# Two gated cross-attention layers, each followed by a routed mixture of experts

A Trainium2 kernel in raw Bass, and a series of changes to it. Each change is traced through the code, then its result is given.

The kernel normalises tokens, runs multi-head cross-attention over 32 batches, a routed expert layer, a second cross-attention over 16 pairs of batches, and a second routed expert layer. TensorE does the matmuls and transposes into the PSUM tensors `ps_s`, `ps_t`, `ps_o` and `ps_m`, while ScalarE and VectorE share the work of evacuating them, exponentials run on ScalarE, and maxima and residual updates run on VectorE. GpSimd prepares queries, low halves and row sums, and SyncE issues the loads and stores. Each engine runs its own instruction stream, with loops peeled at the first trip (those over batches and pairs at the last trip too) and buffers alternating between two slots. Order across engines comes from semaphores, and inside the loops their counts grow with the batch, pair, tile or chunk index.

## The inputs

The reference program's inputs, by name, type and shape:

~~~text
x: float32 [32, 56, 128]
ctx_1024: float32 [32, 1500, 128]
fside_1x16xSxS2_0: float32 [1, 16, 56, 1500]
g_xattn: float32 [2]
g_ffn: float32 [2]
L0_xattn_w_out: float32 [128, 128]
L0_ffn_router_w: float32 [128, 8]
L0_ffn_router_b: float32 [8]
L0_ffn_W1: float32 [8, 128, 64]
L0_ffn_b1: float32 [8, 64]
L0_ffn_W2: float32 [8, 64, 128]
L0_ffn_b2: float32 [8, 128]
L1_xattn_scale_factor: float32 []
L1_ffn_W_router: float32 [128, 8]
L1_ffn_b_router: float32 [8]
L1_ffn_W1: float32 [8, 128, 512]
L1_ffn_b1: float32 [8, 512]
L1_ffn_W2: float32 [8, 512, 128]
L1_ffn_b2: float32 [8, 128]
~~~

## The kernel

This version passes the check below. Parts that the changes do not touch are left out, as marked.

~~~python
from contextlib import ExitStack
import concourse.bass as bass
from concourse import mybir
ACT = mybir.ActivationFunctionType
ALU = mybir.AluOpType
AX = mybir.AxisListType
F32 = mybir.dt.float32
F16 = mybir.dt.float16
P = 128
B, S, D, S2 = 32, 56, 128, 1500
H = 16
HD = D // H
T = B * S
ROWS = H * S
TILES = ROWS // P
KP = 125
KC = S2 // KP
TH = 3
KT = S2 // TH
CT = KC // TH
KE = KP + 1
KTE = CT * KE
GH = 4
NG = H // GH
GR = GH * S
GD = GH * HD
TERMS = 3
STACKED = 16 * TERMS * NG
ST = TERMS * GD
TT = T // P
NQ = 4
TQ = T // NQ
E = 8
F0, F1 = 64, 512
EPS = 1e-5
BANK = 512
HALF = 64
SCALE0 = HD ** -0.5
ROUTE_EXP = 13
ROUTE_STEPS = 18
def pieces(t):
    out, r = [], t * P
    while r < (t + 1) * P:
        g = r // GR
        n = min((g + 1) * GR, (t + 1) * P) - r
        at = r - t * P
        if n < P:
            n = 64 if n >= 64 and at % 64 == 0 else 32
        out.append((g, r, n))
        r += n
    return out
def flamingo(nc, x, ctx_, bias, g_xattn, g_ffn, w_out, r_w0, r_b0, w1_0, b1_0, w2_0, b2_0, scale1,
             r_w1, r_b1, w1_1, b1_1, w2_1, b2_1, ident, ident16, diag4, diag4h, row_q, row_head,
             sel0, sel1, mean_w, rank, out):
    with ExitStack() as stack:
        def sb(name, shape, dt=F32):
            return stack.enter_context(nc.sbuf_tensor(name, shape, dt))
        def sem(name):
            return stack.enter_context(nc.semaphore(name))
# ... lines 60 to 123 left out
        ps_s = stack.enter_context(nc.psum_tensor("ps_s", [P, TH, BANK], F32))
        ps_t = stack.enter_context(nc.psum_tensor("ps_t", [P, TH, BANK], F32))
        ps_o = stack.enter_context(nc.psum_tensor("ps_o", [P, BANK], F32))
        ps_m = stack.enter_context(nc.psum_tensor("ps_m", [P, BANK], F32))
# ... lines 128 to 191 left out
        b2_sum = sem("b2_sum")
        acc_set = sem("acc_set")
        y_done = sem("y_done")
        y_mul = sem("y_mul")
        y_add = sem("y_add")
        mixed1 = sem("mixed1")
        ctx2_in = [[sem(f"ctx2_in{r}{u}") for u in range(2)] for r in range(2)]
        q2_zero = sem("q2_zero")
        q2_done = sem("q2_done")
        t2_raw = sem("t2_raw")
        e2_act = sem("e2_act")
        e2_dve = sem("e2_dve")
        scored2 = sem("scored2")
        negmax2 = sem("negmax2")
        probs2 = sem("probs2")
# ... lines 207 to 229 left out
        CONSTS = 16 * len(consts)
        ctx_v = ctx_.rearrange("b (c p) d -> b p c d", p=KP)
        bias_v = bias.rearrange("a h q k -> (a h q) k").rearrange("(t p) k -> p t k", p=P)
        def kv_third(u, j):
            return kv[0:KP, u, CT * D * j:CT * D * (j + 1)]
        NORM_IN = [(xT_done, NQ), (updated, B), (mixed0, NQ), (updated2, B // 2)]
        def chunk(c):
            return slice(TQ * c, TQ * (c + 1))
        def var_bank(c):
            return (ps_o if c % 2 else ps_m)[:, 0:TQ]
        def norm_tensor(pe, r):
            sem_in, n_in = NORM_IN[r]
            pe.wait_ge(sem_in, n_in)
            def mean(c):
                if c >= 2:
                    pe.wait_ge(ln_cent, NQ * r + c - 1)
                pe.matmul(ps_t[:, c % 2, 0:TQ], mean_sb[:, :], resid[:, chunk(c)], start=True, stop=True).then_inc(ln_mean, 1)
            def variance(c):
                pe.wait_ge(ln_sq, NQ * r + c + 1)
                if c >= 2:
                    pe.wait_ge(ln_std, NQ * r + c - 1)
                pe.matmul(var_bank(c), mean_sb[:, :], sq[:, chunk(c)], start=True, stop=True).then_inc(ln_var, 1)
            mean(0)
            for c in range(NQ):
# ... lines 254 to 256 left out
        def norm_scalar(act, r):
            for c in range(NQ):
                act.wait_ge(ln_cent, NQ * r + c + 1)
                act.activation(sq[:, chunk(c)], normed[:, chunk(c)], ACT.Square).then_inc(ln_sq, 1)
            act.wait_ge(eps_set, 1)
            for c in range(NQ):
                act.wait_ge(ln_var, NQ * r + c + 1)
                act.activation(rstd[:, chunk(c)], var_bank(c), ACT.Sqrt, bias=eps_sb[:, 0:1]).then_inc(ln_std, 1)
        def norm_vector(dve, r):
            for c in range(NQ):
                dve.wait_ge(ln_mean, NQ * r + c + 1)
                dve.tensor_tensor(normed[:, chunk(c)], resid[:, chunk(c)], ps_t[:, c % 2, 0:TQ], ALU.subtract).then_inc(ln_cent, 1)
            for c in range(NQ):
                dve.wait_ge(ln_std, NQ * r + c + 1)
                dve.reciprocal(rstd[:, chunk(c)], rstd[:, chunk(c)]).then_inc(ln_inv, 1)
                dve.wait_ge(ln_inv, NQ * r + c + 1)
                dve.tensor_tensor(normed[:, chunk(c)], normed[:, chunk(c)], rstd[:, chunk(c)], ALU.mult).then_inc(ln_done, 1)
        def four_tiles(i):
            bank = ps_s[:, i // 4, :] if i < 4 * TH else ps_t[:, 0, :]
            return bank[:, P * (i % 4):P * (i % 4 + 1)]
        def route_tensor(pe, layer):
            pe.wait_ge(ln_done, NQ * (2 * layer + 2))
            for i in range(TT):
                last = pe.matmul(ps_o[:, E * i:E * (i + 1)], normed[:, P * i:P * (i + 1)], rw_sb[:, layer, :], start=True, stop=True)
            last.then_inc(logits, 1)
            pe.wait_ge(routed, layer + 1)
            for i in range(TT):
                last = pe.transpose(four_tiles(i)[0:E, :], rt[2][:, i, :], id_sb[:, :])
            last.then_inc(wT_raw, 1)
        def route_scalar(act, layer):
            act.wait_ge(route_step, ROUTE_STEPS * layer + ROUTE_EXP)
            act.activation(rm[:, 3, :], rm[:, 2, :], ACT.Exp).then_inc(route_exp, 1)
        def route_vector(dve, layer):
            step = [ROUTE_STEPS * layer]
            def link(instruction):
                step[0] += 1
                instruction.then_inc(route_step, 1)
                dve.wait_ge(route_step, step[0])
            def per_token(v):
                return v.unsqueeze(2).broadcast_to([P, TT, E])
            def one_hot(dst, src, top):
                link(dve.tensor_reduce(rm[:, top, :], src[:, :, :], axis=AX.X, op=ALU.max))
                link(dve.tensor_tensor(dst[:, :, :], src[:, :, :], per_token(rm[:, top, :]), ALU.is_equal))
                link(dve.tensor_tensor(dst[:, :, :], dst[:, :, :], rank_sb[:, :].unsqueeze(1).broadcast_to([P, TT, E]), ALU.mult))
                link(dve.tensor_reduce(rm[:, 1, :], dst[:, :, :], axis=AX.X, op=ALU.max))
                link(dve.tensor_tensor(dst[:, :, :], dst[:, :, :], per_token(rm[:, 1, :]), ALU.is_equal))
# ... lines 303 to 320 left out
            for c in range(NQ):
                n = min(4 * P, T - 4 * P * c)
                bank = ps_s[:, c, :] if c < TH else ps_t[:, 0, :]
                dve.tensor_copy(wT[:, 4 * P * c:4 * P * c + n], bank[0:E, 0:n]).then_inc(wT_done, 1)
        PAIRS = E // 2
        def y0_bank(c):
            return (ps_o if c % 2 else ps_m)[:, 0:TQ]
        def mixture0_tensor(pe):
            route_tensor(pe, 0)
            pe.wait_ge(wT_done, NQ)
            def output(k):
                c, i = divmod(k, PAIRS)
                if i == 0:
                    if c >= 2:
                        pe.wait_ge(mixed0, c - 1)
                    pe.matmul(y0_bank(c), b2_sb[:, 0, :], wT[:, chunk(c)], start=True, stop=False)
                pe.wait_ge(weighted, k + 1)
                pe.matmul(y0_bank(c), w20_sb[:, i, :], mix[:, 2 + k % 2, :], start=False, stop=i == PAIRS - 1).then_inc(y_part, 1)
            for k in range(NQ * PAIRS):
                c, i = divmod(k, PAIRS)
                if k >= 2:
                    pe.wait_ge(gelu_done, k - 1)
                pe.matmul(ps_s[:, k % 2, 0:TQ], w10_sb[:, 2 * i:2 * i + 2, :].rearrange("p e f -> p (e f)"),
                          normed[:, chunk(c)], start=True, stop=True).then_inc(hidden0, 1)
                if k >= 2:
                    pe.wait_ge(weighted, k - 1)
                pe.matmul(ps_t[:, k % 2, 0:TQ], sel0_sb[:, i, :], wT[:, chunk(c)], start=True, stop=True).then_inc(spread0, 1)
                if k >= 1:
                    output(k - 1)
            output(NQ * PAIRS - 1)
        def mixture0_scalar(act):
            route_scalar(act, 0)
            for k in range(NQ * PAIRS):
                act.wait_ge(hidden0, k + 1)
                if k >= 2:
                    act.wait_ge(weighted, k - 1)
                act.activation(mix[:, k % 2, :], ps_s[:, k % 2, 0:TQ], ACT.Gelu, bias=b10_sb[:, k % PAIRS:k % PAIRS + 1]).then_inc(gelu_done, 1)
        def mixture0_vector(dve):
            route_vector(dve, 0)
            for k in range(NQ * PAIRS):
# ... lines 361 to 366 left out
                if i == PAIRS - 1:
                    dve.wait_ge(y_part, k + 1)
                    dve.scalar_tensor_tensor(out=resid[:, chunk(c)], in0=y0_bank(c), scalar=gates[:, 2:3], in1=resid[:, chunk(c)],
                                             op0=ALU.mult, op1=ALU.add).then_inc(mixed0, 1)
        NP2 = B // 2
        def pairs(eng, pair):
            pair(0, 0, 0)
            with eng.Fori(0, (NP2 - 2) // 2) as i:
                pair(2 * i + 1, 1, i)
                pair(2 * i + 2, 0, i + 1)
            pair(NP2 - 1, 1, NP2 // 2 - 1, last=True)
        def act_before(p):
            return 6 * p + 4
        def dve_before(p):
            return 3 * p + 2
        def turned_before(p):
            return 0 if isinstance(p, int) and p == 0 else 9 * p - 3
        def second_attention_sync(sp):
            def load(p, r):
                for u in range(2):
                    sp.dma_start(kv2[r][u][0:KP, :].rearrange("p (c d) -> p c d", d=D),
                                 ctx_v[bass.ds(2 * p + u, 1), :, :, :].rearrange("a p c d -> p (a c) d")).then_inc(ctx2_in[r][u], 16)
            sp.wait_ge(attended, B)
            load(0, 0)
            for dst, src in ((w11_sb, w1_1.rearrange("e d f -> d e f")),
                             (w21_sb, w2_1.rearrange("e (k p) d -> p e k d", p=P))):
                sp.dma_start(dst, src).then_inc(w1_in, 16)
            def pair(p, r, k, last=False):
                if not last:
                    if not isinstance(p, int) or p > 0:
                        sp.wait_ge(pv2, p)
                        sp.sem_inc(passed, 1)
                    load(p + 1, 1 - r)
            pairs(sp, pair)
            for c in range(NQ):
                n = min(4, TT - 4 * c)
                sp.wait_ge(out_sb, c + 1)
                sp.dma_start(out.rearrange("b s d -> (b s) d")[4 * P * c:4 * P * c + P * n, :].rearrange("(i p) d -> p i d", p=P),
                             xin[:, 4 * c:4 * c + n, :]).then_inc(stored, 16)
            sp.wait_ge(stored, 16 * NQ)
        def second_attention_pool(pool):
            pool.wait_ge(ln_done, NQ * 3)
            pool.memset(q2[:, :, :, :], 0.0).then_inc(q2_zero, 1)
            pool.wait_ge(q2_zero, 1)
            def queries(p, r):
                pool.tensor_tensor(q2[:, r, :, 0:S], normed[:, bass.ds(2 * S * p, 2 * S)].rearrange("p (u q) -> p u q", u=2),
                                   scale_sb[:, 0:1].unsqueeze(2).broadcast_to([P, 2, S]), ALU.mult).then_inc(q2_done, 1)
            queries(0, 0)
            def pair(p, r, k, last=False):
                if not last:
                    if not isinstance(p, int) or p > 0:
                        pool.wait_ge(scored2, p)
                    queries(p + 1, 1 - r)
            pairs(pool, pair)
        def second_attention_scalar(act):
            def keys_out(p, r):
                for u in range(2):
                    for j in range(2):
                        act.wait_ge(t2_raw, turned_before(p) + TH * u + j + 1)
                        act.activation(k2T[:, r, u, KT * j:KT * (j + 1)], ps_t[:, j, 0:KT], ACT.Copy).then_inc(e2_act, 1)
            act.wait_ge(ln_done, NQ * 3)
            keys_out(0, 0)
            def pair(p, r, k, last=False):
                act.wait_ge(negmax2, p + 1)
                act.activation(sc[:, r, :].rearrange("p (j n) -> p j n", j=TH), ps_s[:, :, 0:KT], ACT.Exp, bias=negmax[:, 0:1],
                               accum_out=rowsum[:, 0, 0:1]).then_inc(probs2, 1)
                if not last:
                    keys_out(p + 1, 1 - r)
                for q in range(2):
                    act.wait_ge(t2_raw, 9 * p + (6 if last else 12) + q + 1)
                    act.activation(p2T[0:KP, CT * q:CT * (q + 1), :], ps_t[0:KP, q, :].rearrange("p (c n) -> p c n", n=P),
                                   ACT.Copy).then_inc(e2_act, 1)
            pairs(act, pair)
        def second_attention_vector(dve):
            def keys_out(p, r):
                for u in range(2):
                    dve.wait_ge(t2_raw, turned_before(p) + TH * u + TH)
                    dve.tensor_copy(k2T[:, r, u, 2 * KT:3 * KT], ps_t[:, 2, 0:KT]).then_inc(e2_dve, 1)
            def update(p):
                dve.wait_ge(o2_raw, p + 1)
                r = resid[:, bass.ds(2 * S * p, 2 * S)].rearrange("p (u q) -> p u q", u=2)
                dve.scalar_tensor_tensor(out=r, in0=ps_m[:, 0:P].rearrange("p (u q) -> p u q", u=2)[:, :, 0:S],
                                         scalar=gates[:, 1:2], in1=r, op0=ALU.mult, op1=ALU.add).then_inc(updated2, 1)
            keys_out(0, 0)
            def pair(p, r, k, last=False):
                dve.wait_ge(scored2, p + 1)
                dve.tensor_reduce(negmax[:, 0:1], ps_s[:, :, 0:KT], axis=AX.XY, op=ALU.max, negate=True).then_inc(negmax2, 1)
                if not isinstance(p, int) or p > 0:
                    update(p - 1)
                if not last:
                    keys_out(p + 1, 1 - r)
                dve.wait_ge(t2_raw, 9 * p + (9 if last else 15))
                dve.tensor_copy(p2T[0:KP, 2 * CT:3 * CT, :], ps_t[0:KP, 2, :].rearrange("p (c n) -> p c n", n=P)).then_inc(e2_dve, 1)
                dve.wait_ge(probs2, p + 1)
                dve.reciprocal(r2[:, 0:1], rowsum[:, 0, 0:1]).then_inc(inv2, 1)
                dve.wait_ge(inv2, p + 1)
                dve.wait_ge(pv2, p + 1)
                if not isinstance(p, int) or p > 0:
                    dve.wait_ge(o2_raw, p)
                dve.tensor_scalar(o2[:, :], ps_o[:, 0:D], r2[:, 0:1], None, ALU.mult).then_inc(normal2, 1)
            pairs(dve, pair)
            update(NP2 - 1)
        def second_attention_tensor(pe):
            def keys(p, r, k):
                for u in range(2):
                    pe.wait_ge(ctx2_in[r][u], 16 * (k + 1))
                    for j in range(TH):
                        if not isinstance(p, int) or p > 0:
                            if j < 2:
                                pe.wait_ge(e2_act, act_before(p - 1) - 2 + 2 * u + j + 1)
                            else:
                                pe.wait_ge(e2_dve, dve_before(p - 1) + u)
                        elif u == 1:
                            if j < 2:
                                pe.wait_ge(e2_act, j + 1)
                            else:
                                pe.wait_ge(e2_dve, 1)
                        for c in range(CT):
                            cc = CT * j + c
                            last = pe.transpose(ps_t[:, j, KP * c:KP * (c + 1)], kv2[r][u][0:KP, D * cc:D * (cc + 1)], id_sb[0:KP, 0:KP])
                        last.then_inc(t2_raw, 1)
            def turn_output(p):
                pe.wait_ge(normal2, p + 1)
                if not isinstance(p, int) or p > 0:
                    pe.wait_ge(updated2, p)
                pe.transpose(ps_m[:, 0:P], o2[:, :], id_sb[:, :]).then_inc(o2_raw, 1)
            keys(0, 0, 0)
            def pair(p, r, k, last=False):
                pe.wait_ge(q2_done, p + 1)
                pe.wait_ge(e2_act, act_before(p) - (2 if not isinstance(p, int) or p > 0 else 0))
                pe.wait_ge(e2_dve, dve_before(p))
                if not isinstance(p, int) or p > 0:
                    pe.wait_ge(probs2, p)
                for j in range(TH):
                    for u in range(2):
                        last_mm = pe.matmul(ps_s[HALF * u:HALF * (u + 1), j, 0:KT], q2[:, r, u, :], k2T[:, r, u, KT * j:KT * (j + 1)],
                                            start=True, stop=True)
                last_mm.then_inc(scored2, 1)
                if not isinstance(p, int) or p > 0:
                    turn_output(p - 1)
                if not last:
                    keys(p + 1, 1 - r, k + r)
                pe.wait_ge(probs2, p + 1)
                for q in range(TH):
                    if q < 2:
                        pe.wait_ge(e2_act, act_before(p) + (-2 if last else 2) + q + 1)
                    else:
                        pe.wait_ge(e2_dve, dve_before(p) + (0 if last else 2))
                    for c in range(CT):
                        cc = CT * q + c
                        last_mm = pe.transpose(ps_t[0:KP, q, P * c:P * (c + 1)], sc[:, r, KP * cc:KP * (cc + 1)], id_sb[:, :])
                    last_mm.then_inc(t2_raw, 1)
                pe.wait_ge(e2_act, act_before(p) + (2 if last else 6))
                pe.wait_ge(e2_dve, dve_before(p) + (1 if last else 3))
                if not isinstance(p, int) or p > 0:
                    pe.wait_ge(normal2, p)
                for c in range(KC):
                    for u in range(2):
                        last_mm = pe.matmul(ps_o[HALF * u:HALF * (u + 1), 0:D], p2T[0:KP, c, HALF * u:HALF * (u + 1)],
                                            kv2[r][u][0:KP, D * c:D * (c + 1)], start=c == 0, stop=c == KC - 1)
                last_mm.then_inc(pv2, 1)
            pairs(pe, pair)
            turn_output(NP2 - 1)
        FK = F1 // P
        def chunks(eng, body):
            body(0, first=True)
            with eng.Fori(1, NQ) as c:
                body(c)
        def tokens(c):
            return bass.ds(TQ * c, TQ)
        def hidden_bank(f):
            return (ps_s[:, f, 0:TQ] if f < TH else ps_t[:, 0, 0:TQ])
        def y1_bank(e):
            return (ps_o if e % 2 else ps_m)[:, 0:TQ]
        def mixture1_tensor(pe):
            route_tensor(pe, 1)
            pe.wait_ge(wT_done, 2 * NQ)
            pe.wait_ge(w1_in, 32)
            def output(k, e, f):
                if f == 0 and (not isinstance(k, int) or k >= 2):
                    pe.wait_ge(y_mul, k - 1)
                pe.wait_ge(hid_dve if f % 2 else hid_act, FK // 2 * k + f // 2 + 1)
                last = pe.matmul(y1_bank(e), w21_sb[:, e, f, :], mix[:, FK * (e % 2) + f, :], start=f == 0, stop=f == FK - 1)
                if f == FK - 1:
                    last.then_inc(y_done, 1)
            def body(c, first=False):
                for e in range(E):
                    k = E * c + e
                    start = first and e == 0
                    for f in range(FK):
                        if not start:
                            pe.wait_ge(hid_dve if f % 2 else hid_act, FK // 2 * (k - 1) + f // 2 + 1)
                        pe.matmul(hidden_bank(f), w11_sb[:, e, P * f:P * (f + 1)], normed[:, tokens(c)], start=True, stop=True).then_inc(hidden1, 1)
                        if not start:
                            output(k - 1, (e - 1) % E, f)
                    if not start:
                        pe.wait_ge(spread_out, k)
                        pe.sem_inc(passed, 1)
                    pe.matmul(ps_t[:, 1, 0:TQ], sel1_sb[:, e, :], wT[:, tokens(c)], start=True, stop=True).then_inc(spread1, 1)
                    if e == 0:
                        if not first:
                            pe.wait_ge(acc_set, c)
                            pe.sem_inc(passed, 1)
                        pe.matmul(ps_t[:, 2, 0:TQ], b2_sb[:, 1, :], wT[:, tokens(c)], start=True, stop=True).then_inc(b2_sum, 1)
            chunks(pe, body)
            for f in range(FK):
                output(E * NQ - 1, E - 1, f)
            pe.wait_ge(mixed1, NQ)
            for i in range(TT):
                last = pe.transpose(four_tiles(i), resid[:, P * i:P * (i + 1)], id_sb[:, :])
                if i % 4 == 3 or i == TT - 1:
                    last.then_inc(out_raw, 1)
        def mixture1_scalar(act):
            route_scalar(act, 1)
            def body(c, first=False):
                for e in range(E):
                    k = E * c + e
                    for f in range(0, FK, 2):
                        act.wait_ge(hidden1, FK * k + f + 1)
                        if not isinstance(k, int) or k >= 2:
                            act.wait_ge(y_done, k - 1)
                        act.activation(mix[:, FK * (e % 2) + f, :], hidden_bank(f), ACT.Relu, bias=b11_sb[:, e, f:f + 1]).then_inc(hid_act, 1)
                    act.wait_ge(spread1, k + 1)
                    if not isinstance(k, int) or k >= 2:
                        act.wait_ge(y_mul, k - 1)
                    act.activation(mix[:, 2 * FK + e % 2, :], ps_t[:, 1, 0:TQ], ACT.Copy).then_inc(spread_out, 1)
            chunks(act, body)
        def mixture1_vector(dve):
            route_vector(dve, 1)
            prod, total = mix[:, 2 * FK + 2, :], mix[:, 2 * FK + 3, :]
            def weigh(k, e):
                dve.wait_ge(y_done, k + 1)
                dve.wait_ge(spread_out, k + 1)
                if not isinstance(k, int) or k >= 1:
                    dve.wait_ge(y_add, k)
                dve.tensor_tensor(prod, y1_bank(e), mix[:, 2 * FK + e % 2, :], ALU.mult).then_inc(y_mul, 1)
                dve.wait_ge(y_mul, k + 1)
                dve.tensor_tensor(total, total, prod, ALU.add).then_inc(y_add, 1)
            def finish(c):
                dve.wait_ge(y_add, E * (c + 1))
                r = resid[:, tokens(c)]
                dve.scalar_tensor_tensor(out=r, in0=total, scalar=gates[:, 3:4], in1=r, op0=ALU.mult, op1=ALU.add).then_inc(mixed1, 1)
            def body(c, first=False):
                for e in range(E):
                    k = E * c + e
# ... lines 612 to 635 left out
        def batches(eng, batch):
            batch(0, 0, first=True)
            with eng.Fori(0, (B - 2) // 2) as i:
                batch(2 * i + 1, 1)
                batch(2 * i + 2, 0)
            batch(B - 1, 1, last=True)
        @block.sync
        def _(sp):
            sp.dma_start(xin, x.rearrange("b s d -> (b s) d").rearrange("(i p) d -> p i d", p=P)).then_inc(x_in, 16)
            for dst, src in consts:
                sp.dma_start(dst, src).then_inc(consts_in, 16)
            def load_ctx(b, u, j):
                sp.dma_start(kv_third(u, j).rearrange("p (c d) -> p c d", d=D),
                             ctx_v[bass.ds(b, 1), :, CT * j:CT * (j + 1), :].rearrange("a p c d -> p (a c) d")
                             ).then_inc(ctx_in[j], 16)
            def stack_keys(b, u, j, first=False):
                sp.wait_ge(kt_done, TH * b + j + 1)
                if not first:
                    sp.sem_inc(passed, 1)
                    sp.wait_ge(scored, TH * TILES * (b - 1))
                for term, half in enumerate((0, 0, 1)):
                    for g in range(NG):
                        sp.dma_start(kst[GD * term:GD * (term + 1), u, KTE * (TH * g + j):KTE * (TH * g + j + 1)],
                                     kT16[GD * g:GD * (g + 1), half, KTE * j:KTE * (j + 1)]).then_inc(kst_in[j], 16)
            for j in range(TH):
                load_ctx(0, 0, j)
            sp.dma_start(bias_sb[:, :, :], bias_v).then_inc(bias_in, 16)
            for term, (half, ready) in enumerate(((h16, q_high), (l16, q_low), (h16, q_high))):
                sp.wait_ge(ready, 1)
                for g in range(NG):
                    sp.dma_start(qst[GD * term:GD * (term + 1), g, :], half[GD * g:GD * (g + 1), :]).then_inc(qst_in, 16)
            for j in range(TH):
                stack_keys(0, 0, j, first=True)
            def batch(b, u, first=False, last=False):
                if not last:
                    for j in range(TH):
                        if not first:
                            sp.wait_ge(pv_part, TH * (b - 1) + j + 1)
                            sp.sem_inc(passed, 1)
                        load_ctx(b + 1, 1 - u, j)
                    for j in range(TH):
                        stack_keys(b + 1, 1 - u, j, first=first)
            batches(sp, batch)
            second_attention_sync(sp)
        @block.gpsimd
        def _(pool):
            pool.wait_ge(consts_in, CONSTS)
            pool.wait_ge(ln_done, NQ)
            pool.wait_ge(q_high, 1)
            pool.tensor_tensor(l16, normed[:, :], h16, ALU.subtract).then_inc(q_low, 1)
            def low(b, u, j, first=False):
                pool.wait_ge(k_high, TH * b + j + 1)
                s = slice(CT * D * j, CT * D * (j + 1))
                pool.tensor_tensor(k16[0:KP, 1, s], kv_third(u, j), k16[0:KP, 0, s], ALU.subtract).then_inc(k_low, 1)
            def queries(b, u, first=False):
                if not first:
                    pool.wait_ge(scored, TH * TILES * (b - 1))
                for g in range(NG):
                    dst = qbd[0:ST, u, GR * g:GR * (g + 1)].rearrange("p (h q) -> p h q", h=GH)
                    q = qst[0:ST, g, bass.ds(S * b, S)].unsqueeze(1).broadcast_to([ST, GH, S])
                    m = diag4h_sb[0:ST, :].unsqueeze(2).broadcast_to([ST, GH, S])
                    done = pool.tensor_tensor(dst, q, m, ALU.mult)
                done.then_inc(q_ready, 1)
            def row_sums(b, u, first=False):
                pool.wait_ge(probs, TILES * (b + 1))
                if not first:
                    pool.wait_ge(attended, b)
                pool.sem_inc(passed, 1)
                pool.tensor_copy(rs16[:, 0, :], rowsum[:, u, :]).then_inc(rs_part, 1)
                pool.wait_ge(rs_part, 2 * b + 1)
                pool.tensor_tensor(rs16[:, 1, :], rowsum[:, u, :], rs16[:, 0, :], ALU.subtract).then_inc(rs_part, 1)
                pool.wait_ge(rs_part, 2 * b + 2)
                for half in range(2):
                    r = rs16[:, half, :].unsqueeze(2).broadcast_to([P, TILES, S])
                    done = pool.tensor_tensor(rsel[:, half, :, :], rowq_sb[:, :, :], r, ALU.mult)
                done.then_inc(rsel_done, 1)
            for j in range(TH):
                low(0, 0, j, first=True)
            pool.wait_ge(qst_in, STACKED)
            queries(0, 0, first=True)
            def batch(b, u, first=False, last=False):
                if not last:
                    queries(b + 1, 1 - u, first=first)
                    for j in range(TH):
                        low(b + 1, 1 - u, j)
                row_sums(b, u, first=first)
# ... lines 722 to 724 left out
        def _(act):
            act.wait_ge(consts_in, CONSTS)
            act.activation(gates[:, :], gates_in[:, :], ACT.Tanh).then_inc(gates_done, 1)
            norm_scalar(act, 0)
            act.wait_ge(ln_done, NQ)
            act.activation(h16, normed[:, :], ACT.Copy).then_inc(q_high, 1)
            def evacuate(b, n, t):
                for q in range(2):
                    act.wait_ge(t_raw, TH * n + q + 1)
                    dst = ptT[0:KP, :].rearrange("p (c r) -> p c r", r=ROWS)
                    act.activation(dst[:, CT * q:CT * (q + 1), P * t:P * (t + 1)],
                                   ps_t[0:KP, q, :].rearrange("p (c r) -> p c r", r=P), ACT.Copy).then_inc(t_act, 1)
            def exponent(n, s, t, u):
                act.wait_ge(negmaxed, n + 1)
                act.activation(sc[:, s, :], sc[:, s, :], ACT.Exp, bias=negmax[:, s:s + 1],
                               accum_out=rowsum[:, u, t:t + 1]).then_inc(probs, 1)
            def batch(b, u, first=False, last=False):
                for t in range(TILES):
                    n = TILES * b + t
                    if not (first and t == 0):
                        evacuate(b, n - 1, (t - 1) % TILES)
                    if t == TILES - 1 and not (first or last):
                        act.wait_ge(rsel_done, b)
                    exponent(n, (u + t) % 2, t, u)
            batches(act, batch)
            evacuate(B - 1, TILES * B - 1, TILES - 1)
            norm_scalar(act, 1)
            mixture0_scalar(act)
            norm_scalar(act, 2)
# ... lines 754 to 757 left out
        def _(dve):
# ... lines 759 to 767 left out
            def high(b, u, j):
                dve.wait_ge(ctx_in[j], 16 * (b + 1))
                if not isinstance(b, int) or b > 0:
                    dve.wait_ge(kt_raw, TH * (b - 1) + j + 1)
                s = slice(CT * D * j, CT * D * (j + 1))
                dve.tensor_copy(k16[0:KP, 0, s], kv_third(u, j)).then_inc(k_high, 1)
            def keys_out(b, j):
                dve.wait_ge(kt_raw, TH * b + j + 1)
                if not isinstance(b, int) or b > 0:
                    dve.wait_ge(kst_in[j], STACKED * b)
                dve.tensor_copy(kT16[:, :, KTE * j:KTE * (j + 1)], ps_kt[:, :, 0:KTE]).then_inc(kt_done, 1)
            def bias_max(n, s, t):
                for j in range(TH):
                    dve.wait_ge(scored, TH * n + j + 1)
                    if j == 0 and (not isinstance(n, int) or n >= 2):
                        dve.wait_ge(t_raw, TH * (n - 1))
                    dve.sem_inc(passed, 1)
                    dve.tensor_tensor_reduce(
                        out=sc[:, s, KT * j:KT * (j + 1)], in0=ps_s[:, j, 0:KT], in1=bias_sb[:, t, KT * j:KT * (j + 1)],
                        scale=SCALE0, scalar=-3.0e38, op0=ALU.add, op1=ALU.max,
                        accum_out=mx[:, s, j:j + 1]).then_inc(biased, 1)
                dve.wait_ge(biased, TH * (n + 1))
                dve.tensor_reduce(negmax[:, s:s + 1], mx[:, s, :], axis=AX.X, op=ALU.max,
                                  negate=True).then_inc(negmaxed, 1)
            def evacuate(n, t):
                dve.wait_ge(t_raw, TH * (n + 1))
                dst = ptT[0:KP, :].rearrange("p (c r) -> p c r", r=ROWS)
                dve.tensor_copy(dst[:, 2 * CT:3 * CT, P * t:P * (t + 1)],
                                ps_t[0:KP, 2, :].rearrange("p (c r) -> p c r", r=P)).then_inc(t_dve, 1)
            def combine(b):
                dve.wait_ge(attended, b + 1)
                if not isinstance(b, int) or b > 0:
                    dve.wait_ge(projected, b)
                m = diag4_sb[:, :].unsqueeze(2).broadcast_to([P, GH, S])
                dve.tensor_tensor(o_mask[:, :, :], pv_acc.rearrange("p (h q) -> p h q", h=GH), m, ALU.mult).then_inc(comb_step, 1)
                dve.reciprocal(r_inv[:, :], r_acc).then_inc(comb_step, 1)
                dve.wait_ge(comb_step, 3 * b + 1)
                dve.tensor_reduce(o_sum[:, :], o_mask[:, :, :].rearrange("p h q -> p q h"), axis=AX.X, op=ALU.add
                                  ).then_inc(comb_step, 1)
                dve.wait_ge(comb_step, 3 * b + 3)
                dve.tensor_tensor(comb[:, :], o_sum[:, :], r_inv[:, :], ALU.mult).then_inc(combined, 1)
            def update(b):
                dve.wait_ge(projected, b + 1)
                r = resid[:, bass.ds(S * b, S)]
                dve.scalar_tensor_tensor(out=r, in0=ps_m[:, 0:S], scalar=gates[:, 0:1], in1=r,
                                         op0=ALU.mult, op1=ALU.add).then_inc(updated, 1)
            dve.wait_ge(qst_in, STACKED)
            dve.memset(k16[96:P, :, :], 0.0).then_inc(k_zero, 1)
            dve.wait_ge(k_zero, 1)
            for j in range(TH):
                high(0, 0, j)
            for j in range(TH):
                keys_out(0, j)
            dve.wait_ge(bias_in, 16)
            dve.wait_ge(gates_done, 1)
            def batch(b, u, first=False, last=False):
                for t in range(TILES):
                    n = TILES * b + t
                    bias_max(n, (u + t) % 2, t)
                    if not (first and t == 0):
                        evacuate(n - 1, (t - 1) % TILES)
                    if not first and t == 1:
                        combine(b - 1)
                    if not first and t == 2:
                        update(b - 1)
                    if not last and 2 <= t <= 4:
                        high(b + 1, 1 - u, t - 2)
                    if not last and 3 <= t <= 5:
                        keys_out(b + 1, t - 3)
# ... lines 837 to 847 left out
        def _(pe):
            pe.wait_ge(consts_in, CONSTS)
            pe.wait_ge(x_in, 16)
            for i in range(TT):
                c = i // 4
# ... lines 853 to 858 left out
            norm_tensor(pe, 0)
            def keys(b, j):
                pe.wait_ge(k_low, TH * b + j + 1)
                if isinstance(b, int) and b == 0:
                    if j > 0:
                        pe.wait_ge(kt_done, j)
                else:
                    pe.wait_ge(kt_done, TH * b + j)
                if j == 0 and (not isinstance(b, int) or b > 1):
                    pe.wait_ge(updated, b - 1)
                for half in range(2):
                    for c in range(CT):
                        cc = CT * j + c
                        last = pe.transpose(ps_kt[:, half, KE * c:KE * (c + 1)],
                                            k16[0:KE, half, D * cc:D * (cc + 1)], id16_sb[0:KE, 0:KE])
                last.then_inc(kt_raw, 1)
# ... lines 875 to 888 left out
            def transposes(n, s):
                pe.wait_ge(probs, n + 1)
                for q in range(TH):
                    if not isinstance(n, int) or n > 0:
                        if q < 2:
                            pe.wait_ge(t_act, 2 * (n - 1) + q + 1)
                        else:
                            pe.wait_ge(t_dve, n)
                    for c in range(CT):
                        cc = CT * q + c
                        last = pe.transpose(ps_t[0:KP, q, P * c:P * (c + 1)], sc[:, s, KP * cc:KP * (cc + 1)], id_sb[:, :])
                    last.then_inc(t_raw, 1)
            def attend(b, u):
                pe.wait_ge(t_act, 2 * TILES * (b + 1))
                pe.wait_ge(t_dve, TILES * (b + 1))
                if not isinstance(b, int) or b > 0:
                    pe.wait_ge(combined, b)
                for c in range(KC):
                    for g in range(NG):
                        last = pe.matmul(ps_o[GD * g:GD * (g + 1), 0:GR], kv[0:KP, u, D * c + GD * g:D * c + GD * (g + 1)],
                                         ptT[0:KP, ROWS * c + GR * g:ROWS * c + GR * (g + 1)],
                                         start=c == 0, stop=c == KC - 1)
                    if c % CT == CT - 1:
                        last.then_inc(pv_part, 1)
                pe.wait_ge(rsel_done, b + 1)
                for t in range(TILES):
                    for half in range(2):
                        last = pe.matmul(r_acc, rowhead_sb[:, t, :], rsel[:, half, t, :],
                                         start=t == 0 and half == 0, stop=t == TILES - 1 and half == 1)
                last.then_inc(attended, 1)
            def project(b):
                pe.wait_ge(combined, b + 1)
                if not isinstance(b, int) or b < B - 1:
                    pe.wait_ge(kt_done, TH * (b + 2))
                pe.matmul(ps_m[:, 0:S], wout_sb[:, :], comb[:, :], start=True, stop=True).then_inc(projected, 1)
            for j in range(TH):
                keys(0, j)
            scores(0, 0, 0, 0)
            def batch(b, u, first=False, last=False):
                for t in range(TILES):
                    n = TILES * b + t
                    if t < TILES - 1:
                        scores(b, u, n + 1, t + 1)
                    elif not last:
                        scores(b + 1, 1 - u, n + 1, 0)
                    if t == 0 and not first:
                        attend(b - 1, 1 - u)
                    transposes(n, (u + t) % 2)
                    if t == 2 and not first:
                        project(b - 1)
                    if not last and 3 <= t <= 5:
                        keys(b + 1, t - 3)
# ... lines 941 to 949 left out
_INS = ["x", "ctx_1024", "fside_1x16xSxS2_0", "g_xattn", "g_ffn", "L0_xattn_w_out", "L0_ffn_router_w",
# ... lines 951 to 969 left out
def kernel(**inputs):
# ... lines 971 to 976 left out
    for name in _INS:
# ... lines 978 to 981 left out
        args.append(nc.dram_tensor(f"in_{name}_dram", a.shape, _mybir.dt.from_np(a.dtype), kind="ExternalInput").ap())
    for name, a in _constants().items():
        arrays[f"const_{name}_dram"] = a
        args.append(nc.dram_tensor(f"const_{name}_dram", a.shape, _mybir.dt.from_np(a.dtype), kind="ExternalInput").ap())
    args.append(nc.dram_tensor("out_dram", (B, S, D), _mybir.dt.float32, kind="ExternalOutput").ap())
# ... lines 987 to 990 left out
~~~

## The check

Each version is built for the chip and then run in the instruction-level simulator with its race detector on. The run must end, and the outputs must be finite and agree with the reference within bounds. A version can fail by a data race (a PSUM bank conflict among them), a semaphore race, a deadlock, NaN or inf, wrong values, a read of memory that it has not written, or a refusal by the build. The simulator fills memory that was never written with NaN and refuses most reads of bytes that still belong to an earlier tile.

## Change 1, to the kernel above

~~~diff
--- before.py
+++ after.py
@@ -901,8 +901,6 @@
             def attend(b, u):
                 pe.wait_ge(t_act, 2 * TILES * (b + 1))
                 pe.wait_ge(t_dve, TILES * (b + 1))
-                if not isinstance(b, int) or b > 0:
-                    pe.wait_ge(combined, b)
                 for c in range(KC):
                     for g in range(NG):
                         last = pe.matmul(ps_o[GD * g:GD * (g + 1), 0:GR], kv[0:KP, u, D * c + GD * g:D * c + GD * (g + 1)],
~~~

The change removes from `attend` the PE wait for `combined` to reach `b`, which stood before the matmuls into `ps_o`. Two things are to be checked: whether an earlier wait in PE program order puts `combine(b - 1)`'s read of `pv_acc` before `attend(b)` overwrites it, and whether the read of `r_acc` by `reciprocal` is likewise finished before the `rsel` matmuls rewrite `r_acc`.

PE runs `attend(b)` in `batch(b + 1)` at `t == 0`. One batch earlier, at `t == 2`, it runs `project(b - 1)`, whose first line waits for `combined` to reach `b`. The Trainium skill's TensorE page says that matmuls start and complete in program order, so no matmul of `attend(b)` starts before that wait has passed. For `b = 31`, the `t_act` wait asks for 2 * 7 * 32 = 448, which needs the transposes at `t == 6` of batch 31. `project(30)` stands before them at `t == 2` and waits for 31. `attend(0)` has no earlier `combine`.

`combined` is raised by the last instruction of `combine`, the write of `comb`. Each `combine` adds three to `comb_step`: the multiply that reads `pv_acc`, the `reciprocal` that reads `r_acc`, and the reduce. In `combine(b - 1)` the wait before `comb` asks for 3b, which is all three. `combined` at `b` therefore covers the read of `r_acc` too, and the `rsel` matmuls stand behind the `ps_o` matmuls in the same `attend`.

Verdict: it passes the check.

Result: the version passed the check.

## Change 2, to the kernel above

~~~diff
--- before.py
+++ after.py
@@ -487,8 +487,6 @@
                         last.then_inc(t2_raw, 1)
             def turn_output(p):
                 pe.wait_ge(normal2, p + 1)
-                if not isinstance(p, int) or p > 0:
-                    pe.wait_ge(updated2, p)
                 pe.transpose(ps_m[:, 0:P], o2[:, :], id_sb[:, :]).then_inc(o2_raw, 1)
             keys(0, 0, 0)
             def pair(p, r, k, last=False):
~~~

The change removes from `turn_output` the PE wait for `updated2` to reach `p`, leaving the wait on `normal2`. Two things are to be checked: whether `normal2` reaching `p + 1` implies that `update(p - 1)` has finished reading `ps_m` before the transpose overwrites it, and whether the later reader of `resid` in `norm_tensor` still waits for every `updated2` increment.

`normal2` is raised once per pair, by the `tensor_scalar` that writes `o2`, so pair `p` brings it to `p + 1`. In the VectorE stream of that same pair, `update(p - 1)` stands earlier, right after the `negmax` reduce. Behind it come the copy into `p2T`, the `reciprocal` that raises `inv2`, and `dve.wait_ge(inv2, p + 1)`. The Trainium skill's PSUM page states that VectorE's queue is strict FIFO. The `reciprocal` that `tensor_scalar` waits for was queued behind `update(p - 1)`, so the read of `ps_m` is over when `normal2` reaches `p + 1`. The call `turn_output(NP2 - 1)` waits for 16, which comes from pair 15, after `update(14)`. For `p = 0` there is no earlier update.

`NORM_IN` holds `(updated2, B // 2)`, and `norm_tensor` begins with `pe.wait_ge(sem_in, n_in)`, a wait for 16. Pairs 1 to 15 run `update(0)` to `update(14)`, and `update(NP2 - 1)` after the loop is the sixteenth. All increments are still made and still waited for there before `resid` is read.

Verdict: it passes the check.

Result: the version passed the check.

## Change 3, to the kernel above

~~~diff
--- before.py
+++ after.py
@@ -379,8 +379,6 @@
             return 6 * p + 4
         def dve_before(p):
             return 3 * p + 2
-        def turned_before(p):
-            return 0 if isinstance(p, int) and p == 0 else 9 * p - 3
         def second_attention_sync(sp):
             def load(p, r):
                 for u in range(2):
@@ -409,20 +407,18 @@
             pool.memset(q2[:, :, :, :], 0.0).then_inc(q2_zero, 1)
             pool.wait_ge(q2_zero, 1)
             def queries(p, r):
+                if not isinstance(p, int) or p > 1:
+                    pool.wait_ge(scored2, p - 1)
                 pool.tensor_tensor(q2[:, r, :, 0:S], normed[:, bass.ds(2 * S * p, 2 * S)].rearrange("p (u q) -> p u q", u=2),
                                    scale_sb[:, 0:1].unsqueeze(2).broadcast_to([P, 2, S]), ALU.mult).then_inc(q2_done, 1)
-            queries(0, 0)
             def pair(p, r, k, last=False):
-                if not last:
-                    if not isinstance(p, int) or p > 0:
-                        pool.wait_ge(scored2, p)
-                    queries(p + 1, 1 - r)
+                queries(p, r)
             pairs(pool, pair)
         def second_attention_scalar(act):
             def keys_out(p, r):
                 for u in range(2):
                     for j in range(2):
-                        act.wait_ge(t2_raw, turned_before(p) + TH * u + j + 1)
+                        act.wait_ge(t2_raw, (3 * TH) * p + TH * u + j + 1)
                         act.activation(k2T[:, r, u, KT * j:KT * (j + 1)], ps_t[:, j, 0:KT], ACT.Copy).then_inc(e2_act, 1)
             act.wait_ge(ln_done, NQ * 3)
             keys_out(0, 0)
@@ -440,7 +436,7 @@
         def second_attention_vector(dve):
             def keys_out(p, r):
                 for u in range(2):
-                    dve.wait_ge(t2_raw, turned_before(p) + TH * u + TH)
+                    dve.wait_ge(t2_raw, 9 * p + TH * u + TH)
                     dve.tensor_copy(k2T[:, r, u, 2 * KT:3 * KT], ps_t[:, 2, 0:KT]).then_inc(e2_dve, 1)
             def update(p):
                 dve.wait_ge(o2_raw, p + 1)
@@ -743,8 +739,8 @@
                     n = TILES * b + t
                     if not (first and t == 0):
                         evacuate(b, n - 1, (t - 1) % TILES)
-                    if t == TILES - 1 and not (first or last):
-                        act.wait_ge(rsel_done, b)
+                    if t == 0 and not first:
+                        act.wait_ge(rsel_done, b - 1)
                     exponent(n, (u + t) % 2, t, u)
             batches(act, batch)
             evacuate(B - 1, TILES * B - 1, TILES - 1)
~~~

The change drops `turned_before` for `9 * p` bases in both `keys_out` waits, moves each `queries` call into its own pair behind `scored2`, and moves and lowers the `rsel_done` wait. Two things are to be checked: whether PE can reach each `t2_raw` count before needing the copy that waits for it, and whether `rowsum[:, u, :]` has been read by `row_sums` before `exponent` rewrites it.

`keys` raises `t2_raw` once per `u` and `j`, so `keys(0, 0, 0)` leaves it at 6. In pair 0, PE runs `keys` for pair 1 before the three groups of probability transposes. For `u = 0` it waits for `e2_act` at 3 and 4 and `e2_dve` at 2, all supplied by `keys_out(0, 0)`, and `t2_raw` climbs to 9.

For `u = 1`, `j = 0` PE waits for `e2_act` at 4 - 2 + 2 + 0 + 1 = 5. ScalarE's first copy of `keys_out(1, 1)` is the fifth increment, and it now waits for `t2_raw` at 9 + 0 + 0 + 1 = 10. The tenth increment is the group PE is holding back. PE needs `e2_act` 5, ScalarE needs `t2_raw` 10, and the counts stand at 4 and 9. VectorE is stuck as well, since its first copy for pair 1 asks for 12.

`exponent` in batch `b` rewrites the `rowsum` slot of batch `b - 2`. `rsel_done` at `b - 1` covers `row_sums(b - 2)`, whose `rs_part` wait follows both reads, so that place holds. The second attention stops in pair 0.

Verdict: it deadlocks.

Result: the version deadlocked.

~~~text
DeadlockException: Deadlock detected!
simulate(): machine quiescent with 39 timeline(s) still parked — deadlock:
  core 0 I-1062: parked on SemWait { wait: SyncWait { sync_type: semaphore, id: 177, ant_name: Some("t2_raw"), wait_mode: sem_ge_imm, wait_value: Some(10), wait_reg: None }, receive_overhead_ns: 8 }
  core 0 I-1064: parked on DeviceAcquire { device: Engine { engine: Activation, component: WAIT_STAGE }, role: OTHER, parts: DeviceParts { mask: 65535, mode: 0 } }
  core 0 I-1066: parked on DeviceAcquire { device: Engine { engine: Activation, component: WAIT_STAGE }, role: OTHER, parts: DeviceParts { mask: 65535, mode: 0 } }
  core 0 I-1068: parked on DeviceAcquire { device: Engine { engine: Activation, component: WAIT_STAGE }, role: OTHER, parts: DeviceParts { mask: 65535, mode: 0 } }
[cut]
~~~

## Change 4, to the kernel above

~~~diff
--- before.py
+++ after.py
@@ -409,14 +409,12 @@
             pool.memset(q2[:, :, :, :], 0.0).then_inc(q2_zero, 1)
             pool.wait_ge(q2_zero, 1)
             def queries(p, r):
+                if not isinstance(p, int) or p > 1:
+                    pool.wait_ge(scored2, p - 1)
                 pool.tensor_tensor(q2[:, r, :, 0:S], normed[:, bass.ds(2 * S * p, 2 * S)].rearrange("p (u q) -> p u q", u=2),
                                    scale_sb[:, 0:1].unsqueeze(2).broadcast_to([P, 2, S]), ALU.mult).then_inc(q2_done, 1)
-            queries(0, 0)
             def pair(p, r, k, last=False):
-                if not last:
-                    if not isinstance(p, int) or p > 0:
-                        pool.wait_ge(scored2, p)
-                    queries(p + 1, 1 - r)
+                queries(p, r)
             pairs(pool, pair)
         def second_attention_scalar(act):
             def keys_out(p, r):
@@ -561,12 +559,12 @@
                             output(k - 1, (e - 1) % E, f)
                     if not start:
                         pe.wait_ge(spread_out, k)
-                        pe.sem_inc(passed, 1)
+                    pe.wait_ge(wT_done, 2 * NQ)
                     pe.matmul(ps_t[:, 1, 0:TQ], sel1_sb[:, e, :], wT[:, tokens(c)], start=True, stop=True).then_inc(spread1, 1)
                     if e == 0:
                         if not first:
                             pe.wait_ge(acc_set, c)
-                            pe.sem_inc(passed, 1)
+                        pe.wait_ge(wT_done, 2 * NQ)
                         pe.matmul(ps_t[:, 2, 0:TQ], b2_sb[:, 1, :], wT[:, tokens(c)], start=True, stop=True).then_inc(b2_sum, 1)
             chunks(pe, body)
             for f in range(FK):
@@ -651,7 +649,6 @@
             def stack_keys(b, u, j, first=False):
                 sp.wait_ge(kt_done, TH * b + j + 1)
                 if not first:
-                    sp.sem_inc(passed, 1)
                     sp.wait_ge(scored, TH * TILES * (b - 1))
                 for term, half in enumerate((0, 0, 1)):
                     for g in range(NG):
@@ -743,8 +740,8 @@
                     n = TILES * b + t
                     if not (first and t == 0):
                         evacuate(b, n - 1, (t - 1) % TILES)
-                    if t == TILES - 1 and not (first or last):
-                        act.wait_ge(rsel_done, b)
+                    if t == 0 and not first:
+                        act.wait_ge(rsel_done, b - 1)
                     exponent(n, (u + t) % 2, t, u)
             batches(act, batch)
             evacuate(B - 1, TILES * B - 1, TILES - 1)
~~~

The change moves `queries` into its own pair behind `scored2`, moves and lowers the `rsel_done` wait, drops three `passed` increments and adds two `wT_done` waits. Two things are to be checked: whether the scores matmuls of pair `p - 2` have read `q2[:, r]` before `queries(p, r)` rewrites it, and whether `row_sums` has read `rowsum[:, u, :]` before `exponent` rewrites it.

`queries(p, r)` writes slot `r` of `q2`, last read by the scores of pair `p - 2`. Those six matmuls raise `scored2` once, on the last of them, to `p - 1`, and the Trainium skill's TensorE page says matmuls complete in program order. `pool.wait_ge(scored2, p - 1)` stands ahead of the write for every `p` above 1. Pairs 0 and 1 write the two slots for the first time, after `q2_zero`. There are still 16 calls, so PE's wait for `q2_done` at `p + 1` finds its increment.

`exponent` in batch `b` rewrites `rowsum[:, u, :]`, which batch `b - 2` filled. `rsel_done` rises once per `row_sums`, so `b - 1` covers `row_sums(b - 2)`. Both of its reads raise `rs_part`, and the wait for `2 * b + 2` precedes the multiplies that end it. The wait stands at `t == 0`, ahead of the first write.

The two `wT_done` waits repeat the 2 * 4 = 8 that `mixture1_tensor` has already waited for at its top. The waits on `spread_out`, `acc_set` and `scored` beside the dropped increments remain, and no printed line waits for `passed`.

Verdict: it passes the check.

Result: the version passed the check.

## Change 5, on top of change 4

~~~diff
--- before.py
+++ after.py
@@ -195,7 +195,7 @@
         y_mul = sem("y_mul")
         y_add = sem("y_add")
         mixed1 = sem("mixed1")
-        ctx2_in = [[sem(f"ctx2_in{r}{u}") for u in range(2)] for r in range(2)]
+        ctx2_in = [sem(f"ctx2_in{u}") for u in range(2)]
         q2_zero = sem("q2_zero")
         q2_done = sem("q2_done")
         t2_raw = sem("t2_raw")
@@ -370,28 +370,26 @@
                                              op0=ALU.mult, op1=ALU.add).then_inc(mixed0, 1)
         NP2 = B // 2
         def pairs(eng, pair):
-            pair(0, 0, 0)
+            pair(0, 0)
             with eng.Fori(0, (NP2 - 2) // 2) as i:
-                pair(2 * i + 1, 1, i)
-                pair(2 * i + 2, 0, i + 1)
-            pair(NP2 - 1, 1, NP2 // 2 - 1, last=True)
+                pair(2 * i + 1, 1)
+                pair(2 * i + 2, 0)
+            pair(NP2 - 1, 1, last=True)
         def act_before(p):
             return 6 * p + 4
         def dve_before(p):
             return 3 * p + 2
-        def turned_before(p):
-            return 0 if isinstance(p, int) and p == 0 else 9 * p - 3
         def second_attention_sync(sp):
             def load(p, r):
                 for u in range(2):
                     sp.dma_start(kv2[r][u][0:KP, :].rearrange("p (c d) -> p c d", d=D),
-                                 ctx_v[bass.ds(2 * p + u, 1), :, :, :].rearrange("a p c d -> p (a c) d")).then_inc(ctx2_in[r][u], 16)
+                                 ctx_v[bass.ds(2 * p + u, 1), :, :, :].rearrange("a p c d -> p (a c) d")).then_inc(ctx2_in[u], 16)
             sp.wait_ge(attended, B)
             load(0, 0)
             for dst, src in ((w11_sb, w1_1.rearrange("e d f -> d e f")),
                              (w21_sb, w2_1.rearrange("e (k p) d -> p e k d", p=P))):
                 sp.dma_start(dst, src).then_inc(w1_in, 16)
-            def pair(p, r, k, last=False):
+            def pair(p, r, last=False):
                 if not last:
                     if not isinstance(p, int) or p > 0:
                         sp.wait_ge(pv2, p)
@@ -413,18 +411,17 @@
                     pool.wait_ge(scored2, p - 1)
                 pool.tensor_tensor(q2[:, r, :, 0:S], normed[:, bass.ds(2 * S * p, 2 * S)].rearrange("p (u q) -> p u q", u=2),
                                    scale_sb[:, 0:1].unsqueeze(2).broadcast_to([P, 2, S]), ALU.mult).then_inc(q2_done, 1)
-            def pair(p, r, k, last=False):
+            def pair(p, r, last=False):
                 queries(p, r)
             pairs(pool, pair)
         def second_attention_scalar(act):
             def keys_out(p, r):
                 for u in range(2):
                     for j in range(2):
-                        act.wait_ge(t2_raw, turned_before(p) + TH * u + j + 1)
+                        act.wait_ge(t2_raw, (3 * TH) * p + TH * u + j + 1)
                         act.activation(k2T[:, r, u, KT * j:KT * (j + 1)], ps_t[:, j, 0:KT], ACT.Copy).then_inc(e2_act, 1)
-            act.wait_ge(ln_done, NQ * 3)
             keys_out(0, 0)
-            def pair(p, r, k, last=False):
+            def pair(p, r, last=False):
                 act.wait_ge(negmax2, p + 1)
                 act.activation(sc[:, r, :].rearrange("p (j n) -> p j n", j=TH), ps_s[:, :, 0:KT], ACT.Exp, bias=negmax[:, 0:1],
                                accum_out=rowsum[:, 0, 0:1]).then_inc(probs2, 1)
@@ -438,7 +435,7 @@
         def second_attention_vector(dve):
             def keys_out(p, r):
                 for u in range(2):
-                    dve.wait_ge(t2_raw, turned_before(p) + TH * u + TH)
+                    dve.wait_ge(t2_raw, 9 * p + TH * u + TH)
                     dve.tensor_copy(k2T[:, r, u, 2 * KT:3 * KT], ps_t[:, 2, 0:KT]).then_inc(e2_dve, 1)
             def update(p):
                 dve.wait_ge(o2_raw, p + 1)
@@ -446,7 +443,7 @@
                 dve.scalar_tensor_tensor(out=r, in0=ps_m[:, 0:P].rearrange("p (u q) -> p u q", u=2)[:, :, 0:S],
                                          scalar=gates[:, 1:2], in1=r, op0=ALU.mult, op1=ALU.add).then_inc(updated2, 1)
             keys_out(0, 0)
-            def pair(p, r, k, last=False):
+            def pair(p, r, last=False):
                 dve.wait_ge(scored2, p + 1)
                 dve.tensor_reduce(negmax[:, 0:1], ps_s[:, :, 0:KT], axis=AX.XY, op=ALU.max, negate=True).then_inc(negmax2, 1)
                 if not isinstance(p, int) or p > 0:
@@ -465,9 +462,9 @@
             pairs(dve, pair)
             update(NP2 - 1)
         def second_attention_tensor(pe):
-            def keys(p, r, k):
+            def keys(p, r):
                 for u in range(2):
-                    pe.wait_ge(ctx2_in[r][u], 16 * (k + 1))
+                    pe.wait_ge(ctx2_in[u], 16 * (p + 1))
                     for j in range(TH):
                         if not isinstance(p, int) or p > 0:
                             if j < 2:
@@ -488,8 +485,8 @@
                 if not isinstance(p, int) or p > 0:
                     pe.wait_ge(updated2, p)
                 pe.transpose(ps_m[:, 0:P], o2[:, :], id_sb[:, :]).then_inc(o2_raw, 1)
-            keys(0, 0, 0)
-            def pair(p, r, k, last=False):
+            keys(0, 0)
+            def pair(p, r, last=False):
                 pe.wait_ge(q2_done, p + 1)
                 pe.wait_ge(e2_act, act_before(p) - (2 if not isinstance(p, int) or p > 0 else 0))
                 pe.wait_ge(e2_dve, dve_before(p))
@@ -503,7 +500,7 @@
                 if not isinstance(p, int) or p > 0:
                     turn_output(p - 1)
                 if not last:
-                    keys(p + 1, 1 - r, k + r)
+                    keys(p + 1, 1 - r)
                 pe.wait_ge(probs2, p + 1)
                 for q in range(TH):
                     if q < 2:
@@ -559,12 +556,12 @@
                             output(k - 1, (e - 1) % E, f)
                     if not start:
                         pe.wait_ge(spread_out, k)
-                    pe.wait_ge(wT_done, 2 * NQ)
+                        pe.sem_inc(passed, 1)
                     pe.matmul(ps_t[:, 1, 0:TQ], sel1_sb[:, e, :], wT[:, tokens(c)], start=True, stop=True).then_inc(spread1, 1)
                     if e == 0:
                         if not first:
                             pe.wait_ge(acc_set, c)
-                        pe.wait_ge(wT_done, 2 * NQ)
+                            pe.sem_inc(passed, 1)
                         pe.matmul(ps_t[:, 2, 0:TQ], b2_sb[:, 1, :], wT[:, tokens(c)], start=True, stop=True).then_inc(b2_sum, 1)
             chunks(pe, body)
             for f in range(FK):
@@ -649,6 +646,7 @@
             def stack_keys(b, u, j, first=False):
                 sp.wait_ge(kt_done, TH * b + j + 1)
                 if not first:
+                    sp.sem_inc(passed, 1)
                     sp.wait_ge(scored, TH * TILES * (b - 1))
                 for term, half in enumerate((0, 0, 1)):
                     for g in range(NG):
~~~

The change shares each `ctx2_in` semaphore between both `kv2` slots, rebases the `keys_out` waits to `9 * p`, drops a `ln_done` wait, and swaps `wT_done` waits for `passed` increments. Two things are to be checked: whether `ctx2_in[u]` at `16 * (p + 1)` means that pair's load has landed, and whether PE can reach each `t2_raw` count before needing the copy that waits for it.

SP's `load(0, 0)` sends a DMA into `kv2[0][0]` that adds 16 to `ctx2_in[0]`. Two weight loads follow, and then pair 0. There `p` is the integer 0, so the `pv2` wait is skipped, and `load(1, 1)` sends a DMA into `kv2[1][0]` that adds 16 to the same `ctx2_in[0]`. Nothing in SP's stream has waited for the first DMA.

PE's `keys(0, 0)` waits for `ctx2_in[0]` at 16 * (0 + 1) = 16 and transposes `kv2[0][0]`. The Trainium skill's DMA page says that up to 16 engines finish independently, each adding its part, and that a later DMA in flight on the same semaphore can fill an earlier one's count. Sixteen increments can include those of `load(1, 1)` while `kv2[0][0]` is still landing, so the wait does not identify its load, and a chip can read stale rows.

The `t2_raw` bases hold a second fault: with `t2_raw` at 9, PE needs `e2_act` 5 for `u = 1` of pair 1, and the copy that supplies it waits for 10. That lies in pair 1's `keys`; the ambiguous wait opens `keys(0, 0)`, so it is met first.

Verdict: it fails with a semaphore race.

Result: the version failed with a semaphore race.

~~~text
SemaphoreRace: PE (I-4327) waits for semaphore $171 ctx2_in0 >= 16, which can be met by SP (I-361) (incremented it to 16) and also by SP (I-365) (incremented it to 32): on hardware the wait may pass after either.
~~~

## Change 6, on top of change 1

~~~diff
--- before.py
+++ after.py
@@ -487,8 +487,6 @@
                         last.then_inc(t2_raw, 1)
             def turn_output(p):
                 pe.wait_ge(normal2, p + 1)
-                if not isinstance(p, int) or p > 0:
-                    pe.wait_ge(updated2, p)
                 pe.transpose(ps_m[:, 0:P], o2[:, :], id_sb[:, :]).then_inc(o2_raw, 1)
             keys(0, 0, 0)
             def pair(p, r, k, last=False):
@@ -796,8 +794,6 @@
                                 ps_t[0:KP, 2, :].rearrange("p (c r) -> p c r", r=P)).then_inc(t_dve, 1)
             def combine(b):
                 dve.wait_ge(attended, b + 1)
-                if not isinstance(b, int) or b > 0:
-                    dve.wait_ge(projected, b)
                 m = diag4_sb[:, :].unsqueeze(2).broadcast_to([P, GH, S])
                 dve.tensor_tensor(o_mask[:, :, :], pv_acc.rearrange("p (h q) -> p h q", h=GH), m, ALU.mult).then_inc(comb_step, 1)
                 dve.reciprocal(r_inv[:, :], r_acc).then_inc(comb_step, 1)
~~~

The change removes the `updated2` wait from `turn_output` and the `projected` wait from `combine`. Two things are to be checked: whether `update(p - 1)` has finished reading `ps_m` by the time `normal2` lets `turn_output(p)` overwrite it, and whether an earlier DVE wait ensures that `project(b - 1)` has read `comb` before `combine(b)` rewrites it.

`normal2` reaches `p + 1` through the `tensor_scalar` of VectorE's pair `p`. `update(p - 1)`, which reads `ps_m`, stands earlier in that pair, ahead of the `reciprocal` whose `inv2` increment `tensor_scalar` waits for. The Trainium skill's PSUM page states that VectorE's queue is strict FIFO, so the read of `ps_m` is over when `turn_output(p)` passes its `normal2` wait and transposes into it. For the final call, `p = 15`, the update ahead is `update(14)`.

`comb` is written by `combine(b)` at `t == 1` of VectorE's `batch(b + 1)` and read by PE's `project(b)`, whose matmul raises `projected`. In `batch(b)`, at `t == 2`, VectorE runs `update(b - 1)`, which opens with `dve.wait_ge(projected, b)`. That wait precedes `combine(b)` in the same stream and needs the matmul of `project(b - 1)` to be complete. Batch 31 also runs it: `update(30)` waits for 31.

The version it starts from orders `attend(b)` through the `combined` wait of `project(b - 1)`. That line is untouched, so the accumulators stay protected too.

Verdict: it passes the check.

Result: the version passed the check.

## Change 7, to the kernel above

~~~diff
--- before.py
+++ after.py
@@ -796,8 +796,6 @@
                                 ps_t[0:KP, 2, :].rearrange("p (c r) -> p c r", r=P)).then_inc(t_dve, 1)
             def combine(b):
                 dve.wait_ge(attended, b + 1)
-                if not isinstance(b, int) or b > 0:
-                    dve.wait_ge(projected, b)
                 m = diag4_sb[:, :].unsqueeze(2).broadcast_to([P, GH, S])
                 dve.tensor_tensor(o_mask[:, :, :], pv_acc.rearrange("p (h q) -> p h q", h=GH), m, ALU.mult).then_inc(comb_step, 1)
                 dve.reciprocal(r_inv[:, :], r_acc).then_inc(comb_step, 1)
~~~

The change removes from `combine` the DVE wait for `projected` to reach `b`, leaving the wait on `attended`. Two things are to be checked: whether an earlier wait in DVE program order ensures that `project(b - 1)` has read `comb` before `combine(b)` rewrites it, and whether this also holds for the final `combine`, which follows the loop's last batch.

VectorE writes `comb` in `combine(b)`, which runs at `t == 1` of `batch(b + 1)`. PE reads it in `project(b)`, and the matmul that reads it raises `projected` on completion. One batch earlier, at `t == 2` of `batch(b)`, VectorE runs `update(b - 1)`, whose first line is a wait for `projected` at `b`. That is the count the removed line asked for, and it stands before `combine(b)` in the same stream. `combine(0)` has no earlier reader.

The final call is `combine(31)`. The line `if not first and t == 2:` does not look at `last`, so batch 31 also runs `update(30)`, which waits for `projected` at 31. The final `combine` follows that batch.

The remaining wait gives the same order. `attended` at `b + 1` comes from the last matmul of `attend(b)`, and PE issues `project(b - 1)` one batch before it, at `t == 2`. By the Trainium skill's TensorE page matmuls complete in program order, so `project(b - 1)` has read `comb` by then.

Verdict: it passes the check.

Result: the version passed the check.

## Change 8, on top of change 4

~~~diff
--- before.py
+++ after.py
@@ -559,12 +559,12 @@
                             output(k - 1, (e - 1) % E, f)
                     if not start:
                         pe.wait_ge(spread_out, k)
-                    pe.wait_ge(wT_done, 2 * NQ)
+                        pe.sem_inc(passed, 1)
                     pe.matmul(ps_t[:, 1, 0:TQ], sel1_sb[:, e, :], wT[:, tokens(c)], start=True, stop=True).then_inc(spread1, 1)
                     if e == 0:
                         if not first:
                             pe.wait_ge(acc_set, c)
-                        pe.wait_ge(wT_done, 2 * NQ)
+                            pe.sem_inc(passed, 1)
                         pe.matmul(ps_t[:, 2, 0:TQ], b2_sb[:, 1, :], wT[:, tokens(c)], start=True, stop=True).then_inc(b2_sum, 1)
             chunks(pe, body)
             for f in range(FK):
@@ -649,6 +649,7 @@
             def stack_keys(b, u, j, first=False):
                 sp.wait_ge(kt_done, TH * b + j + 1)
                 if not first:
+                    sp.sem_inc(passed, 1)
                     sp.wait_ge(scored, TH * TILES * (b - 1))
                 for term, half in enumerate((0, 0, 1)):
                     for g in range(NG):
@@ -668,7 +669,7 @@
                     for j in range(TH):
                         if not first:
                             sp.wait_ge(pv_part, TH * (b - 1) + j + 1)
-                            sp.sem_inc(passed, 1)
+                        sp.wait_ge(x_in, 16)
                         load_ctx(b + 1, 1 - u, j)
                     for j in range(TH):
                         stack_keys(b + 1, 1 - u, j, first=first)
@@ -697,7 +698,7 @@
                 pool.wait_ge(probs, TILES * (b + 1))
                 if not first:
                     pool.wait_ge(attended, b)
-                pool.sem_inc(passed, 1)
+                pool.wait_ge(q_low, 1)
                 pool.tensor_copy(rs16[:, 0, :], rowsum[:, u, :]).then_inc(rs_part, 1)
                 pool.wait_ge(rs_part, 2 * b + 1)
                 pool.tensor_tensor(rs16[:, 1, :], rowsum[:, u, :], rs16[:, 0, :], ALU.subtract).then_inc(rs_part, 1)
@@ -778,7 +779,7 @@
                     dve.wait_ge(scored, TH * n + j + 1)
                     if j == 0 and (not isinstance(n, int) or n >= 2):
                         dve.wait_ge(t_raw, TH * (n - 1))
-                    dve.sem_inc(passed, 1)
+                    dve.wait_ge(bias_in, 16)
                     dve.tensor_tensor_reduce(
                         out=sc[:, s, KT * j:KT * (j + 1)], in0=ps_s[:, j, 0:KT], in1=bias_sb[:, t, KT * j:KT * (j + 1)],
                         scale=SCALE0, scalar=-3.0e38, op0=ALU.add, op1=ALU.max,
@@ -815,7 +816,6 @@
                 high(0, 0, j)
             for j in range(TH):
                 keys_out(0, j)
-            dve.wait_ge(bias_in, 16)
             dve.wait_ge(gates_done, 1)
             def batch(b, u, first=False, last=False):
                 for t in range(TILES):
~~~

The change replaces `passed` increments with waits on `x_in`, `q_low` and `bias_in`, moves the `bias_in` wait into `bias_max`, and restores `passed` increments in place of `wT_done` waits. Two things are to be checked: whether `bias_in` is waited for before any read of `bias_sb`, and whether the `x_in` and `q_low` waits can always be met where they now stand.

`bias_sb` is read by `tensor_tensor_reduce` in `bias_max`, as `in1`. The line `dve.wait_ge(bias_in, 16)` now stands directly before that instruction, for every `j` of every tile, so the first read is behind it as well. One DMA raises `bias_in` by 16. SP issues it after `x`, the constants and three `load_ctx` calls, with no semaphore wait in front of it, so VectorE's wait depends on no work of its own.

`x_in` is raised by the first DMA in SP's stream, which also waits for nothing. SP's later `sp.wait_ge(x_in, 16)` finds that DMA already issued, and the `pv_part` wait still stands before each `load_ctx` that reuses a slot. `q_low` is raised by the `l16` subtraction near the top of the GpSimd stream. `row_sums` comes after it in that stream, so its wait for 1 is met once that instruction completes. The `probs` and `attended` waits ahead of it are unchanged.

In `mixture1_tensor` the wait for `wT_done` at 2 * 4 = 8 remains at the top, before every matmul that reads `wT`.

Verdict: it passes the check.

Result: the version passed the check.
